# Stage B scan: pooled states regrouped into adjacent pairs, one GpSimd multiply by C per pair, with new per-unit sets, lag and ring sizes

A Trainium2 kernel in raw Bass, reviewed for correctness before it was run.

## The reference

~~~python
import numpy as np
import jax
import jax.numpy as jnp
def _softmax(x, axis=-1):
    return jax.nn.softmax(x, axis=axis)
def _gelu(x):
    return jax.nn.gelu(x, approximate=True)
def _silu(x):
    return jax.nn.silu(x)
def _sigmoid(x):
    return jax.nn.sigmoid(x)
def _layernorm(x, axis=-1, eps=1e-05):
    m = jnp.mean(x, axis=axis, keepdims=True)
    v = jnp.var(x, axis=axis, keepdims=True)
    return (x - m) / jnp.sqrt(v + eps)
def _scatter_add(tgt, idx, src, axis=0):
    return tgt.at[idx].add(src)
def _segment_sum(src, seg, n):
    return jax.ops.segment_sum(src, seg, n)
kernel_name = 'mk_prb_d1_jaxref_r4_49d362'
def setup_inputs(seed: int=0):
    np.random.seed(seed)
    _w = jnp.asarray
    def _L0_attn_setup():
        import jax, jax.numpy as jnp
        import numpy as np
        from functools import partial
        H = 512
        DI = 1024
        N = 16
        K = 4
        R = 128
        B = 2
        L = 256
        def _silu(v):
            return v * jax.nn.sigmoid(v)
        def _mamba_fwd(x, Win, Wconv, bconv, Wx, Wdt, bdt, Wout, A_log, D):
            sg = jax.lax.stop_gradient
            proj = jnp.einsum('blh,eh->bel', x, Win)
            hs, gate = (proj[:, :DI], proj[:, DI:])
            hs = jax.lax.conv_general_dilated(hs, Wconv, window_strides=(1,), padding=[(K - 1, 0)], dimension_numbers=('NCH', 'OIH', 'NCH'), feature_group_count=DI)
            hs = _silu(hs + bconv[None, :, None])
            ssm_p = jnp.einsum('bdl,pd->blp', hs, Wx)
            dt_in, Bm, Cm = (ssm_p[..., :R], ssm_p[..., R:R + N], ssm_p[..., R + N:])
            dt = jax.nn.softplus(jnp.einsum('blr,dr->bld', dt_in, Wdt) + bdt)
            dt = jnp.transpose(dt, (0, 2, 1))
            A = -jnp.exp(A_log)
            dA = jnp.exp(A[None, :, None, :] * dt[:, :, :, None])
            dBu = sg(dt[:, :, :, None] * Bm[:, None, :, :]) * hs[:, :, :, None]
            dA = sg(dA)
            Cm = sg(Cm)
            xs = (jnp.transpose(dA, (2, 0, 1, 3)), jnp.transpose(dBu, (2, 0, 1, 3)), jnp.transpose(Cm, (1, 0, 2)))
            h0 = jnp.zeros((x.shape[0], DI, N), jnp.float32)
            def step(h, inp):
                dA_t, dBu_t, C_t = inp
                h = dA_t * h + dBu_t
                y = jnp.einsum('bdn,bn->bd', h, C_t)
                return (h, y)
            _, ys = jax.lax.scan(step, h0, xs)
            y = jnp.transpose(ys, (1, 2, 0))
            y = y + hs * D[None, :, None]
            y = y * _silu(gate)
            y = y / 2.0 + sg(y / 2.0)
            return jnp.einsum('bdl,hd->blh', y, Wout)
        key = jax.random.key(seed)
        ks = jax.random.split(key, 10)
        s = 0.02
        return {'x': jax.random.normal(ks[0], (B, L, H), jnp.float32), 'Win': jax.random.normal(ks[1], (2 * DI, H), jnp.float32) * s, 'Wconv': jax.random.normal(ks[2], (DI, 1, K), jnp.float32) * 0.2, 'bconv': jax.random.normal(ks[3], (DI,), jnp.float32) * 0.1, 'Wx': jax.random.normal(ks[4], (R + 2 * N, DI), jnp.float32) * s, 'Wdt': jax.random.normal(ks[5], (DI, R), jnp.float32) * s, 'bdt': jax.random.normal(ks[6], (DI,), jnp.float32) * 0.1, 'Wout': jax.random.normal(ks[7], (H, DI), jnp.float32) * s, 'A_log': jnp.log(jnp.broadcast_to(jnp.arange(1, N + 1, dtype=jnp.float32), (DI, N))), 'D': jnp.ones((DI,), jnp.float32)}
    _L0_attn_in = _L0_attn_setup()
    def _L0_ffn_setup():
        import jax, jax.numpy as jnp
        import numpy as np
        BF16 = jnp.bfloat16
        E4M3 = jnp.float8_e4m3fn
        FEATURES = 512
        HIDDEN = 2048
        B, S = (4, 512)
        def _qdot(x, w, out_dtype=BF16):
            return jnp.dot(x.astype(E4M3), w.astype(E4M3), preferred_element_type=out_dtype)
        key = jax.random.key(seed)
        k1, k2, k3 = jax.random.split(key, 3)
        x = jax.random.normal(k1, (B, S, FEATURES), dtype=BF16)
        w_gating = jax.random.normal(k2, (2, FEATURES, HIDDEN), dtype=jnp.float32) / np.sqrt(FEATURES)
        w_linear = jax.random.normal(k3, (HIDDEN, FEATURES), dtype=jnp.float32) / np.sqrt(HIDDEN)
        return {'x': x, 'w_gating': w_gating, 'w_linear': w_linear}
    _L0_ffn_in = _L0_ffn_setup()
    _d = {'L0_attn_x': _L0_attn_in['x'], 'L0_attn_Win': _L0_attn_in['Win'], 'L0_attn_Wconv': _L0_attn_in['Wconv'], 'L0_attn_bconv': _L0_attn_in['bconv'], 'L0_attn_Wx': _L0_attn_in['Wx'], 'L0_attn_Wdt': _L0_attn_in['Wdt'], 'L0_attn_bdt': _L0_attn_in['bdt'], 'L0_attn_Wout': _L0_attn_in['Wout'], 'L0_attn_A_log': _L0_attn_in['A_log'], 'L0_attn_D': _L0_attn_in['D'], 'L0_ffn_w_gating': _L0_ffn_in['w_gating'], 'L0_ffn_w_linear': _L0_ffn_in['w_linear']}
    _x0 = _d['L0_attn_x']
    _d['L0_attn_x'] = jax.random.normal(jax.random.fold_in(jax.random.key(seed), 1), (4, 512, 512), dtype=_x0.dtype)
    del _x0
    return _d
def reference(L0_attn_x, L0_attn_Win, L0_attn_Wconv, L0_attn_bconv, L0_attn_Wx, L0_attn_Wdt, L0_attn_bdt, L0_attn_Wout, L0_attn_A_log, L0_attn_D, L0_ffn_w_gating, L0_ffn_w_linear):
    def _L0_attn_ref(x, Win, Wconv, bconv, Wx, Wdt, bdt, Wout, A_log, D):
        import jax, jax.numpy as jnp
        import numpy as np
        from functools import partial
        H = 512
        DI = 1024
        N = 16
        K = 4
        R = 128
        B = 2
        L = 256
        def _silu(v):
            return v * jax.nn.sigmoid(v)
        def _mamba_fwd(x, Win, Wconv, bconv, Wx, Wdt, bdt, Wout, A_log, D):
            sg = jax.lax.stop_gradient
            proj = jnp.einsum('blh,eh->bel', x, Win)
            hs, gate = (proj[:, :DI], proj[:, DI:])
            hs = jax.lax.conv_general_dilated(hs, Wconv, window_strides=(1,), padding=[(K - 1, 0)], dimension_numbers=('NCH', 'OIH', 'NCH'), feature_group_count=DI)
            hs = _silu(hs + bconv[None, :, None])
            ssm_p = jnp.einsum('bdl,pd->blp', hs, Wx)
            dt_in, Bm, Cm = (ssm_p[..., :R], ssm_p[..., R:R + N], ssm_p[..., R + N:])
            dt = jax.nn.softplus(jnp.einsum('blr,dr->bld', dt_in, Wdt) + bdt)
            dt = jnp.transpose(dt, (0, 2, 1))
            A = -jnp.exp(A_log)
            dA = jnp.exp(A[None, :, None, :] * dt[:, :, :, None])
            dBu = sg(dt[:, :, :, None] * Bm[:, None, :, :]) * hs[:, :, :, None]
            dA = sg(dA)
            Cm = sg(Cm)
            xs = (jnp.transpose(dA, (2, 0, 1, 3)), jnp.transpose(dBu, (2, 0, 1, 3)), jnp.transpose(Cm, (1, 0, 2)))
            h0 = jnp.zeros((x.shape[0], DI, N), jnp.float32)
            def step(h, inp):
                dA_t, dBu_t, C_t = inp
                h = dA_t * h + dBu_t
                y = jnp.einsum('bdn,bn->bd', h, C_t)
                return (h, y)
            _, ys = jax.lax.scan(step, h0, xs)
            y = jnp.transpose(ys, (1, 2, 0))
            y = y + hs * D[None, :, None]
            y = y * _silu(gate)
            y = y / 2.0 + sg(y / 2.0)
            return jnp.einsum('bdl,hd->blh', y, Wout)
        return _mamba_fwd(x, Win, Wconv, bconv, Wx, Wdt, bdt, Wout, A_log, D)
    def _L0_ffn_ref(x, w_gating, w_linear):
        import jax, jax.numpy as jnp
        import numpy as np
        BF16 = jnp.bfloat16
        E4M3 = jnp.float8_e4m3fn
        FEATURES = 512
        HIDDEN = 2048
        B, S = (4, 512)
        def _qdot(x, w, out_dtype=BF16):
            return jnp.dot(x.astype(E4M3), w.astype(E4M3), preferred_element_type=out_dtype)
        ff_gate = _qdot(x, w_gating[0])
        gate_value = jax.nn.gelu(ff_gate)
        ff1 = _qdot(x, w_gating[1])
        activations = gate_value * ff1
        outputs = _qdot(activations, w_linear)
        return outputs
    x = L0_attn_x
    xn = _layernorm(x, axis=-1)
    x = x + _L0_attn_ref(xn, L0_attn_Win, L0_attn_Wconv, L0_attn_bconv, L0_attn_Wx, L0_attn_Wdt, L0_attn_bdt, L0_attn_Wout, L0_attn_A_log, L0_attn_D) + _L0_ffn_ref(xn, L0_ffn_w_gating, L0_ffn_w_linear)
    return x
_drawn_inputs = setup_inputs
def setup_inputs(seed=0):
    import zlib
    import numpy as np
    out = dict(_drawn_inputs(seed))
    spreads = {'L0_attn_D': (1.0, 0.2)}
    factors = {}
    for name, (base, spread) in spreads.items():
        noise = np.random.default_rng([zlib.crc32(name.encode()), seed]).standard_normal(out[name].shape)
        drawn = base * np.exp(spread * noise) if base else spread * noise
        out[name] = jnp.asarray(drawn.astype(out[name].dtype))
    for name, factor in factors.items():
        out[name] = (out[name] * factor).astype(out[name].dtype)
    return out
~~~

## The kernel before

This version passed the check below.

Parts that the change does not touch are left out, as marked.

~~~python
from collections import namedtuple
from contextlib import ExitStack
import concourse.bass as bass
from concourse import mybir
F32 = mybir.dt.float32
F32R = mybir.dt.float32r
BF16 = mybir.dt.bfloat16
FP8 = mybir.dt.float8e4
U8 = mybir.dt.uint8
ALU = mybir.AluOpType
ACT = mybir.ActivationFunctionType
P = 128
B, L, H = 4, 512, 512
DI, N, TAPS, R = 1024, 16, 4, 128
HID = 2048
T = B * L
HT = H // P
LT = L // P
KU = DI // P
EPS = 1e-5
FP8_MAX = 240.0
Z_CAP = 30.0
C_TAP, C_BCONV, C_BDT, C_D, NCOL = 0, 4, 5, 6, 7
CHUNK = 2048
CHUNKS = (2 * H // P * HID + HID // P * H) // CHUNK
CHUNKS_PER_B = CHUNKS // B
NS = 2
G = N // NS
G_AHEAD = G - 2
G_PER_B = G_AHEAD // (B - 1)
SLOTS = 4
WINS = 4
DTS = 4
SWITCH, GATED, GELU, SKIP = 6, 7, 1, 12
DBUS = 8
FIVE, FOUR = (1, 4, 7, 9, 12), (1, 4, 8, 12)
POOLED = (FIVE,) * KU
POOL_LAG, PE_LAG = 3, 4
HPS, PRODS = 5, 8
EARLY = 6
class Ring:
    def __init__(self, states, size):
        self.size, self.order = size, [(k, n) for k in range(KU) for n in states[k]]
        self.total = len(self.order)
    def slot(self, k, n):
        return self.order.index((k, n)) % self.size
    def count(self, b, k, n):
        return b * self.total + self.order.index((k, n)) + 1
    def until(self, b, k, n=0):
        return b * self.total + sum(at < (k, n) for at in self.order)
    def slot_left(self, b, k, n):
        i = self.order.index((k, n))
        if i >= self.size:
            return b * self.total + i - self.size + 1 + self.total
        return b * self.total + max(j for j, at in enumerate(self.order) if j % self.size == i % self.size) + 1
OWN = tuple(tuple(n for n in range(N) if n not in POOLED[k]) for k in range(KU))
PROD, HP = Ring(OWN, PRODS), Ring(POOLED, HPS)
ADDED = [{n: [m for m in POOLED[k] if min(m + PE_LAG, N - 1) == n] for n in range(N)} for k in range(KU)]
BANKS = 2
HIDS = (3, 3, 3, 3, 4)
FFN_UNITS, MOST = len(HIDS), max(HIDS)
FFN, FFN_COPIED = (5, 5, 5, 5, 4), (10, 10, 10, 10, 8)
OUT_B, OUT_B_COPIED = (11, -3, -3, -3), {(1, 3): 0, (1, 8): 1, (2, 8): 2, (3, 8): 3}
GATE = (12, 11, 11, 11, 12, 12, 12, 3)
OUT_A_LIN = {4: (), 5: (("out_a", 0, -3), ("out_a", 1, 3), ("lin", 0, 6), ("lin", 1, 9)),
             6: (("out_a", 2, -3), ("out_a", 3, 4), ("lin", 2, 7)), 7: (("lin", 3, 6),)}
MADE = {group[:2]: k for k in OUT_A_LIN for group in OUT_A_LIN[k]}
OUT_A_COPIED = {(5, 8): 0, (5, 11): 1, (6, 8): 2, (6, 13): 3}
LIN_COPIED = {(5, 14): 0, (6, 1): 1, (6, 15): 2, (7, 14): 3}
GELU_USED, PORT_GIVEN = 4, 4
BACK = 4
MORE = {("out_a", 2): 5, ("out_a", 3): 6}
LAST = {8: ((1, 4),), 9: ((1, 5), (1, 6)), 11: ((0, 4), (0, 5)), 12: ((0, 6),), 13: ((2, 5),), 14: ((2, 6),), 15: ((3, 6),)}
StageA = namedtuple("StageA", "sync gpsimd vector scalar tensor all_stored")
StageB = namedtuple("StageB", "sync gpsimd vector scalar tensor head_start skip_term")
def build(nc, x, xT, win_hs, win_gate, wdt, wx, cols, alog, wffn, wout, outT):
    dram = [nc.dram_tensor(name, shape, dt, kind="Internal").ap() for name, shape, dt in (
        ("xnT_d", [B, P, HT * L], F32), ("xn8_d", [B, P, HT * L], U8), ("unit_d", [B * KU, P, 3 * L], F32),
        ("bc_d", [B, 2 * N, L], F32), ("w8_d", [CHUNKS, P, CHUNK], U8))]
    with ExitStack() as both:
        ident = both.enter_context(nc.sbuf_tensor("ident", [P, P], F32))
        neg_a = both.enter_context(nc.sbuf_tensor("neg_a", [P, KU, N], F32))
        skip = both.enter_context(nc.sbuf_tensor("skip", [P, KU, 1], F32))
        b_head = both.enter_context(nc.sbuf_tensor("b_head", [P, G_AHEAD * NS, L], F32))
        c_head = both.enter_context(nc.sbuf_tensor("c_head", [P, G_AHEAD * NS, L], F32))
        unit = both.enter_context(nc.sbuf_tensor("unit", [P, 2, 3, L], F32))
        b_head_loaded = both.enter_context(nc.semaphore("b_head_loaded"))
        c_loaded = [both.enter_context(nc.semaphore(f"c_loaded{g}")) for g in range(G)]
        unit_loaded = [both.enter_context(nc.semaphore(f"unit_loaded{i}")) for i in range(2)]
        ahead = b_head, c_head, unit, b_head_loaded, c_loaded, unit_loaded
        def sem(name):
            return both.enter_context(nc.semaphore(name))
        handed = namedtuple("Handed", "proj_ready conv_ready dt_ready stored")(
            sem("proj_ready"), sem("conv_ready"), sem("dt_ready"), sem("stored"))
        first = stage_a(nc, x, win_hs, wx, wdt, cols, alog, wffn, ident, neg_a, skip, ahead, dram, sem, handed)
        second = stage_b(nc, xT, win_gate, wout, outT, ident, neg_a, skip, ahead, dram, sem, handed)
        block = both.enter_context(nc.Block())
        @block.sync
        def _(sp):
            first.sync(sp)
            second.sync(sp, first.all_stored)
        @block.gpsimd
        def _(pool):
            first.gpsimd(pool, second.head_start)
            second.gpsimd(pool)
        @block.vector
        def _(dve):
            first.vector(dve)
            second.vector(dve)
        @block.scalar
        def _(act):
            first.scalar(act, second.skip_term)
            second.scalar(act)
        @block.tensor
        def _(pe):
            first.tensor(pe)
            second.tensor(pe)
def stage_a(nc, x, win_hs, wx, wdt, cols, alog, wffn, ident, neg_a, skip, ahead, dram, sem, handed):
    xnT_d, xn8_d, unit_d, bc_d, w8_d = dram
    b_head, c_head, unit, b_head_loaded, c_loaded, unit_loaded = ahead
    with ExitStack() as ctx:
        def sb(name, shape, dt=F32):
            return ctx.enter_context(nc.sbuf_tensor(name, shape, dt))
        def ps(name, shape):
            return ctx.enter_context(nc.psum_tensor(name, shape, F32))
        win_hi = sb("win_hi", [P, KU, HT * P], F32R)
        win_lo = sb("win_lo", [P, KU, HT * P], F32R)
        xnT_hi = sb("xnT_hi", [P, HT, L], F32R)
        xnT_lo = sb("xnT_lo", [P, HT, L], F32R)
        xnT = sb("xnT", [P, HT, L])
        xn8 = sb("xn8", [P, HT, L], U8)
        win_rest = sb("win_rest", [P, 2, HT * P])
        wx_hi = sb("wx_hi", [P, KU, R], F32R)
        wx_lo = sb("wx_lo", [P, KU, R], F32R)
        wbc = sb("wbc", [P, KU, 2, 2 * N], F32R)
        conv = sb("conv", [P, 2, L])
        hs_hi = sb("hs_hi", [P, 2, L], F32R)
        hs_lo = sb("hs_lo", [P, 2, L], F32R)
        x_rest = c_head
        stats = sb("stats", [P, LT, 6])
        moments = sb("moments", [P, LT, 2])
        vare, sd, rstd, newton = (sb(n, [P, LT]) for n in ("vare", "sd", "rstd", "newton"))
        cols_sb = sb("cols_sb", [P, KU, NCOL])
        unit_rows = unit[:, :, :, :].rearrange("p i w l -> p (i w) l")
        xn = unit_rows[:, 0:LT, :]
        win_sb = [unit_rows[:, LT, :], unit_rows[:, LT + 1, :], win_rest[:, 0, :], win_rest[:, 1, :]]
        wdt_sb = sb("wdt_sb", [P, DI])
        hs = sb("hs", [P, KU, L])
        dtin = sb("dtin", [P, L])
        bc = sb("bc", [2 * N, L])
        bc_low = sb("bc_low", [2 * N, L])
        soft = sb("soft", [P, 3, L])
        dt_du = sb("dt_du", [P, DTS, 2, L])
        wf = sb("wf", [P, CHUNK])
        wx_sb = wf[:, 0:KU * (R + 2 * N)].rearrange("p (k r) -> p k r", k=KU)
        w8 = sb("w8", [P, CHUNK], U8)
        tp = [ps(f"tp{i}", [P, L]) for i in range(2)]
        proj = [ps(f"proj{i}", [P, L]) for i in range(3)]
        dt_ps = ps("dt_ps", [P, L])
        bc_ps = ps("bc_ps", [P, L])
        z_bank = [ps("z_ps", [P, L]), dt_ps, bc_ps]
        ident_zero, ident_ready = sem("ident_zero"), sem("ident_ready")
        const_loaded, wdt_loaded = sem("const_loaded"), sem("wdt_loaded")
        alog_loaded, neg_a_ready = sem("alog_loaded"), sem("neg_a_ready")
        x_loaded, x_rest_loaded = sem("x_loaded"), sem("x_rest_loaded")
        var_ready, sd_ready = sem("var_ready"), sem("sd_ready")
        xn_ready, xn_used = sem("xn_ready"), sem("xn_used")
        tp_ready, xnT_ready, xnT_stored = sem("tp_ready"), sem("xnT_ready"), sem("xnT_stored")
        xn8_ready = sem("xn8_ready")
        xn8_stored = sem("xn8_stored")
        wf_loaded, w8_ready, w8_stored = sem("wf_loaded"), sem("w8_ready"), sem("w8_stored")
        win_loaded, win_split = [sem(f"win_loaded{i}") for i in range(WINS)], sem("win_split")
        win_hi_ready, wx_hi_ready, wx_split = sem("win_hi_ready"), sem("wx_hi_ready"), sem("wx_split")
        lo_ready = sem("lo_ready")
        hs_hi_ready, hs_lo_ready, ssm_summed = sem("hs_hi_ready"), sem("hs_lo_ready"), sem("ssm_summed")
        proj_ready, conv_ready, dt_ready = handed.proj_ready, handed.conv_ready, handed.dt_ready
        tap_ready, hs_ready = sem("tap_ready"), sem("hs_ready")
        hs_stored = [sem(f"hs_stored{i}") for i in range(2)]
        dtin_copied, bc_copied, bc_stored = sem("dtin_copied"), sem("bc_copied"), sem("bc_stored")
        bc_low_copied = sem("bc_low_copied")
        dt_mm, z_ready, exp_done, soft_ready = sem("dt_mm"), sem("z_ready"), sem("exp_done"), sem("soft_ready")
        du_ready = sem("du_ready")
        dt_du_stored = [sem(f"dt_du_stored{i}") for i in range(DTS)]
        dve_done = sem("dve_done")
        waited = sem("waited")
# ... lines 186 to 191 left out
        def sync_a(sp):
# ... lines 193 to 195 left out
            def load_x(b):
                tiles = x_rest[:, (b - 1) * LT:b * LT, :] if b else xn
                sp.dma_start(tiles, x[b * L:(b + 1) * L, :].rearrange("(t p) h -> p t h", p=P)
                             ).then_inc(x_rest_loaded if b else x_loaded, 16)
            def load_chunk(c):
# ... lines 201 to 274 left out
        def gpsimd_a(pool, head_start):
            nc.gpsimd.memset(ident[:, :], 0.0).then_inc(ident_zero, 1)
            pool.wait_ge(ident_zero, 1)
            nc.gpsimd.affine_select(out=ident[:, :], in_=ident[:, :], compare_op=ALU.not_equal, fill=1.0,
                                    base=0, pattern=[[-1, P]], channel_multiplier=1).then_inc(ident_ready, 1)
            for k in range(KU):
                pool.wait_ge(win_hi_ready, k + 1)
                nc.gpsimd.tensor_tensor(win_lo[:, k, :], win_sb[k % WINS], win_hi[:, k, :], ALU.subtract).then_inc(win_split, 1)
                if k == WINS:
                    pool.wait_ge(wx_hi_ready, 1)
                    nc.gpsimd.tensor_tensor(wx_lo[:, :, :], wx_sb[:, :, 0:R], wx_hi[:, :, :], ALU.subtract)
                    nc.gpsimd.tensor_tensor(wbc[:, :, 1, :], wx_sb[:, :, R:], wbc[:, :, 0, :], ALU.subtract).then_inc(wx_split, 1)
            def body(b, last):
                for k in range(KU):
                    pool.wait_ge(hs_hi_ready, b * KU + k + 1)
                    pool.wait_ge(ssm_summed, b * KU + k + 1)
                    nc.gpsimd.tensor_tensor(hs_lo[:, k % 2, :], hs[:, k, :], hs_hi[:, k % 2, :], ALU.subtract).then_inc(hs_lo_ready, 1)
                if last:
                    head_start(pool)
                for k in range(KU):
                    pool.wait_ge(dt_ready, b * KU + k + 1 + KU)
                    nc.gpsimd.tensor_tensor(dt_du[:, k % DTS, 1, :], dt_du[:, k % DTS, 0, :], hs[:, k, :], ALU.mult).then_inc(du_ready, 1)
            run_batches(pool, body)
        def vector_a(dve):
            LN_LINKS, CONV_LINKS = 7, TAPS - 2
# ... lines 300 to 313 left out
            def normalise(b, x_tile):
                dve.wait_ge(sd_ready, b + 1)
                link(nc.vector.reciprocal(rstd[:, :], sd[:, :]))
                link(nc.vector.tensor_tensor(newton[:, :], rstd[:, :], rstd[:, :], ALU.mult))
                link(nc.vector.tensor_tensor(newton[:, :], newton[:, :], vare[:, :], ALU.mult))
                link(nc.vector.tensor_scalar(newton[:, :], newton[:, :], -0.5, 1.5, ALU.mult, ALU.add))
                link(nc.vector.tensor_tensor(rstd[:, :], rstd[:, :], newton[:, :], ALU.mult))
                for t in range(LT):
                    ins = nc.vector.tensor_scalar(xn[:, t, :], x_tile(t), moments[:, t, 0:1], rstd[:, t:t + 1],
                                                  ALU.subtract, ALU.mult)
                ins.then_inc(xn_ready, 1)
            def low_tiles(b, first, last):
# ... lines 326 to 339 left out
            def convolve(b, k):
                dve.wait_ge(tap_ready, b * KU + k + 1)
                for back in range(1, TAPS):
                    ins = nc.vector.scalar_tensor_tensor(
                        out=conv[:, k % 2, back:L], in0=proj[k % 3][:, 0:L - back],
                        scalar=cols_sb[:, k, C_TAP + TAPS - 1 - back:C_TAP + TAPS - back],
                        in1=conv[:, k % 2, back:L], op0=ALU.mult, op1=ALU.add)
                    if back < TAPS - 1:
                        link(ins)
                ins.then_inc(conv_ready, 1)
            convolve(0, 0)
            dve.wait_ge(neg_a_ready, 1)
            nc.vector.tensor_scalar(neg_a[:, :, :], neg_a[:, :, :], -1.0, None, ALU.mult).then_inc(neg_a_ready, 1)
            dve.wait_ge(x_rest_loaded, 16 * (B - 1))
            def body(b, last):
# ... lines 355 to 576 left out
def stage_b(nc, xT, win_gate, wout, outT, ident, neg_a, skip, ahead, dram, sem, handed):
# ... lines 578 to 580 left out
    with ExitStack() as ctx:
        def sb(name, shape, dt=F32):
            return ctx.enter_context(nc.sbuf_tensor(name, shape, dt))
        def ps(name, shape):
            return ctx.enter_context(nc.psum_tensor(name, shape, F32))
        dbu = sb("dbu", [P, DBUS, L])
        prod = sb("prod", [P, PRODS, L])
        hp = sb("hp", [P, HPS, L])
        ident_bf = sb("ident_bf", [P, P], BF16)
        b_all = [b_head[:, g * NS:(g + 1) * NS, :] for g in range(G_AHEAD)]
        b_all += [sb(f"b_all{g}", [P, NS, L])[:, :, :] for g in range(G_AHEAD, G)]
        c_all = [c_head[:, g * NS:(g + 1) * NS, :] for g in range(G_AHEAD)]
        c_all += [sb(f"c_all{g}", [P, NS, L])[:, :, :] for g in range(G_AHEAD, G)]
        wgate = sb("wgate", [P, 2, HT * P])
        xnT = sb("xnT_b", [P, HT, L])
# ... lines 596 to 620 left out
        prod_ready, prod_used = sem("prod_ready"), sem("prod_used")
        hp_ready, hp_used = sem("hp_ready"), sem("hp_used")
        ident_bf_ready, skip_ready = sem("ident_bf_ready"), sem("skip_ready")
        y_t_ready, back_mm, y2_ready = sem("y_t_ready"), sem("back_mm"), sem("y2_ready")
# ... lines 625 to 643 left out
        def state_left(b, k, n):
            if n in POOLED[k]:
                return scanned, (b * KU + k) * N + n + 1
            return prod_ready, PROD.count(b, k, n)
# ... lines 648 to 659 left out
        def skip_term(act, b, k):
            act.wait_ge(unit_loaded[k % 2], unit_loads(b, k))
            nc.scalar.activation(unit[:, k % 2, 2, :], unit[:, k % 2, 2, :], ACT.Copy, scale=skip[:, k, 0:1]).then_inc(skip_ready, 1)
        def two_states(slot, n):
            twice = unit[:, slot, 1:2, :].broadcast_to([P, NS, L])
            return nc.gpsimd.tensor_tensor(dbu[:, n % DBUS:n % DBUS + NS, :], twice, b_all[n // NS], ALU.mult)
        def head_start(pool):
            pool.wait_ge(unit_loaded[0], unit_loads(0, 0))
# ... lines 668 to 674 left out
        def sync_b(sp, all_stored):
            def wait(semaphore, value):
                sp.wait_ge(semaphore, value)
                sp.sem_inc(waited, 1)
            def load_unit(u, slot):
                sp.dma_start(unit[:, slot, :, :].rearrange("p w l -> p (w l)"), row(unit_d, u)).then_inc(unit_loaded[slot], 16)
            def load_wgate(k):
                sp.dma_start(wgate[:, k % 2, :], win_gate[k]).then_inc(wgate_loaded[k % 2], 16)
# ... lines 683 to 686 left out
            def load_wffn(k):
                for j in range(HIDS[k]):
                    tile = sum(HIDS[:k]) + j
                    at = (k % 2 * MOST + j) * (CHUNK // 2)
                    sp.dma_start(w8_sb[:, at:at + CHUNK // 2],
                                 w8_d[tile // 2, :, tile % 2 * (CHUNK // 2):(tile % 2 + 1) * (CHUNK // 2)]).then_inc(wffn_loaded[k % 2], 16)
            def load_wlin():
                sp.dma_start(w8_sb[:, :].rearrange("p (c n) -> p c n", c=HID // P * H // CHUNK),
# ... lines 695 to 708 left out
            for g in range(G_AHEAD, G):
                load_states(0, g, b_all, 0, b_loaded)
                load_states(0, g, c_all, N, c_loaded)
            load_wgate(1)
            load_wffn(1)
# ... lines 714 to 717 left out
            def loads(b, k, opening):
# ... lines 719 to 729 left out
                    load_wffn(k + 1)
                if k == FFN_UNITS:
                    wait(ffn_mm, ffn_groups(b, k))
                    load_wlin()
                    if not last_batch:
                        load_xn8(b + 1)
                if k == KU - 1 and not last_batch:
                    for g in range(G):
                        wait(dbu_ready, u * N + (g + 1) * NS)
                        load_states(b + 1, g, b_all, 0, b_loaded)
                        wait(prod_ready, PROD.until(b, k, (g + 1) * NS))
                        wait(hp_ready, HP.until(b, k, (g + 1) * NS))
                        load_states(b + 1, g, c_all, N, c_loaded)
                        if g == 5:
                            wait(lin_mm, b * HT + HT)
                            load_wffn(0)
                            wait(gate_mm, u + 1)
                            load_xnT(b + 1)
            def outs(b, k):
                store_out(b - 1, k)
                wait(out_stored[k], b * 16)
                load_acc(b, k)
            for k in range(HT):
                loads(0, k, True)
            for b in range(B - 1):
                for k in range(HT, KU):
                    loads(b, k, False)
                for k in range(HT):
                    loads(b + 1, k, False)
                    outs(b + 1, k)
            for k in range(HT, KU):
                loads(B - 1, k, False)
            for h in range(HT):
                store_out(B - 1, h)
            for h in range(HT):
                wait(out_stored[h], 16 * B)
        def scalar_b(act):
            def sum_of(b, k):
                act.wait_ge(hp_used, HP.until(b, k + 1) + HP.total)
                nc.scalar.activation(y_t[:, :], yT[k % 2][:, :], ACT.Copy).then_inc(y_t_ready, 1)
            def body(b, k, opening):
                u = b * KU + k
                before = (k - 1) % KU
                first = opening and k == 0
                for n in range(N):
                    if n == GELU and 1 <= k <= FFN_UNITS:
                        act.wait_ge(ffn_copied, ffn_groups(b, k))
                        tiles = gate_bf[:, 0:HIDS[k - 1], :]
                        nc.scalar.activation(tiles, tiles, ACT.Gelu_apprx_tanh).then_inc(gelu_ready, 1)
                        nc.scalar.preload_act_table_set("natural_log_exp_and_others")
                    if n == SWITCH and first:
                        nc.scalar.activation(ident_bf[:, :], ident[:, :], ACT.Copy).then_inc(ident_bf_ready, 1)
                    if n == SWITCH and not first:
                        sum_of((u - 1) // KU, before)
                        act.wait_ge(gate_mm, u)
                        if not (opening and k == 1):
                            act.wait_ge(y2_ready, u - 1)
                        nc.scalar.activation(sg[:, :], mm[plan[(before, "gate", 0)][0]][:, :], ACT.Silu).then_inc(sg_ready, 1)
                        nc.scalar.preload_act_table_set("natural_log_exp_and_others")
                    if n == 0:
                        act.wait_ge(unit_loaded[k % 2], unit_loads(b, k))
                    if n == SKIP and not (b == B - 1 and k == KU - 1):
                        skip_term(act, b + (k + 1) // KU, (k + 1) % KU)
                    if n >= SLOTS:
                        act.wait_ge(*state_left(b, k, n - SLOTS))
                    elif not first:
                        act.wait_ge(*state_left((u - 1) // KU, before, n - SLOTS + N))
                    nc.scalar.activation(da[n % SLOTS][:, :], unit[:, k % 2, 0, :], ACT.Exp,
                                         scale=neg_a[:, k, n:n + 1]).then_inc(da_ready, 1)
                    if k < FFN_UNITS and 0 <= n - FFN_COPIED[k] < 2 * HIDS[k]:
                        at = n - FFN_COPIED[k]
                        if at == 0 and first:
                            act.wait_ge(handed.stored, 1)
                        if at == 0 and not first:
                            act.wait_ge(act8_ready, b * FFN_UNITS + k)
                        act.wait_ge(ffn_mm, ffn_groups(b, k) + at + 1)
                        nc.scalar.activation((gate_bf, up_bf)[at % 2][:, at // 2, :], mm[plan[(k, "ffn", at)][0]][:, :],
                                             ACT.Copy).then_inc(ffn_copied, 1)
                    if (k, n) in OUT_B_COPIED and not opening:
                        h = OUT_B_COPIED[k, n]
                        act.wait_ge(out_b_mm, b * HT + h + 1)
                        nc.scalar.activation(acc[:, h, :], mm[plan[(h, "out_b", h)][0]][:, :], ACT.Copy).then_inc(out_b_added, 1)
                    if (k, n) in OUT_A_COPIED:
                        h = OUT_A_COPIED[k, n]
                        act.wait_ge(out_a_mm, b * HT + h + 1)
                        nc.scalar.activation(acc[:, h, :], mm[plan[(MADE["out_a", h], "out_a", h)][0]][:, :], ACT.Copy).then_inc(out_a_added, 1)
                    if (k, n) in LIN_COPIED:
                        h = LIN_COPIED[k, n]
                        act.wait_ge(lin_mm, b * HT + h + 1)
                        act.wait_ge(out_b_mm, b * HT + HT)
                        nc.scalar.activation(ffn_bf[:, h, :], mm[plan[(MADE["lin", h], "lin", h)][0]][:, :], ACT.Copy).then_inc(lin_copied, 1)
            run_units(act, body)
            act.wait_ge(gate_mm, B * KU)
            act.wait_ge(y2_ready, B * KU - 1)
            nc.scalar.activation(sg[:, :], mm[plan[(KU - 1, "gate", 0)][0]][:, :], ACT.Silu).then_inc(sg_ready, 1)
            sum_of(B - 1, KU - 1)
        def gpsimd_b(pool):
            def make_dbu(b, k, n, opening):
                u = b * KU + k
                if n == 0:
                    pool.wait_ge(unit_loaded[k % 2], unit_loads(b, k))
                if k == 0 and n % NS == 0:
                    if n >= G_AHEAD * NS:
                        pool.wait_ge(b_loaded[n // NS], b * 16 + 16)
                    elif not opening:
                        pool.wait_ge(b_loaded[n // NS], b * 16)
                if not (opening and k == 0 and n < DBUS):
                    pool.wait_ge(scanned, u * N + n + NS - DBUS)
                two_states(k % 2, n).then_inc(dbu_ready, NS)
            def body(b, k, opening):
                u = b * KU + k
                for n in range(N):
                    if n % NS == 0 and not (opening and k == 0 and n < EARLY):
                        make_dbu(b, k, n, opening)
                    m = n - POOL_LAG
                    if m in POOLED[k]:
                        tile = hp[:, HP.slot(k, m), :]
                        if 1 <= k <= FFN_UNITS and m == PORT_GIVEN:
                            pool.wait_ge(act8_ready, b * FFN_UNITS + k)
                            pool.sem_inc(waited, 1)
                        pool.wait_ge(scanned, u * N + m + 1)
                        if k == 0 and (m % NS == 0 or m - 1 not in POOLED[k]):
                            pool.wait_ge(c_loaded[m // NS], b * 16 + 16)
                        nc.gpsimd.tensor_tensor(tile, tile, c_all[m // NS][:, m % NS, :], ALU.mult).then_inc(hp_ready, 1)
            run_units(pool, body)
        def vector_b(dve):
            def times_c(b, k, n):
                slot = PROD.slot(k, n)
                dve.wait_ge(scanned, (b * KU + k) * N + n + 1)
                dve.wait_ge(prod_used, PROD.slot_left(b, k, n))
                if k == 0 and (n % NS == 0 or n - 1 not in OWN[k]):
                    dve.wait_ge(c_loaded[n // NS], b * 16 + 16)
                nc.vector.tensor_tensor(prod[:, slot, :], da[n % SLOTS][:, :], c_all[n // NS][:, n % NS, :], ALU.mult).then_inc(prod_ready, 1)
            def gated(u, k):
                if u == 0:
                    dve.wait_ge(handed.stored, 1)
                dve.wait_ge(back_mm, u + 1)
                dve.wait_ge(sg_ready, u + 1)
                nc.vector.tensor_tensor(y2[:, k, :], yT[k % 2][:, :], sg[:, :], ALU.mult).then_inc(y2_ready, 1)
            def add_second_half(b, h, bank):
                dve.wait_ge(out_b_mm, b * HT + h + 1 + HT)
                dve.wait_ge(out_a_added, b * HT + h + 1)
                nc.vector.tensor_tensor(acc[:, h, :], bank[:, :], acc[:, h, :], ALU.add).then_inc(out_b_added, 1)
            def body(b, k, opening):
                u = b * KU + k
                first = opening and k == 0
                for n in range(N):
                    dve.wait_ge(da_ready, u * N + n + 1)
                    dve.wait_ge(dbu_ready, u * N + n + 1)
                    state = da[n % SLOTS][:, :]
                    if n in POOLED[k]:
                        dve.wait_ge(hp_used, HP.slot_left(b, k, n))
                        state = hp[:, HP.slot(k, n), :]
                    nc.vector.tensor_tensor_scan(state, da[n % SLOTS][:, :], dbu[:, n % DBUS, :], 0.0,
                                                 ALU.mult, ALU.add).then_inc(scanned, 1)
                    if n > 0 and n - 1 in OWN[k]:
                        times_c(b, k, n - 1)
                    elif n == 0 and k > 0:
                        times_c(b, k - 1, N - 1)
                    elif n == 0 and not opening:
                        times_c(b - 1, KU - 1, N - 1)
                    if 1 <= k <= FFN_UNITS and n == GELU_USED:
                        tiles = gate_bf[:, 0:HIDS[k - 1], :]
                        dve.wait_ge(gelu_ready, b * FFN_UNITS + k)
                        nc.vector.tensor_tensor(tiles, tiles, up_bf[:, 0:HIDS[k - 1], :], ALU.mult).then_inc(act_bf_ready, 1)
                        dve.wait_ge(act_bf_ready, b * FFN_UNITS + k)
                        dve.sem_inc(waited, 1)
                        nc.vector.tensor_scalar(act8[:, sum(HIDS[:k - 1]):sum(HIDS[:k]), :].bitcast(FP8), gate_bf[:, 0:HIDS[k - 1], :],
                                                FP8_MAX, -FP8_MAX, ALU.min, ALU.max, saturate=False).then_inc(act8_ready, 1)
                    if n == GATED and not first:
                        gated(u - 1, (k - 1) % KU)
            run_units(dve, body)
            times_c(B - 1, KU - 1, N - 1)
            gated(B * KU - 1, KU - 1)
            for h in range(HT):
                add_second_half(B - 1, h, last_banks[h])
        def tensor_b(pe):
            def back(u, k):
                pe.wait_ge(y_t_ready, u + 1)
                for t in range(LT):
                    ins = nc.tensor.transpose(yT[k % 2][:, t * P:(t + 1) * P], y_t[:, t * P:(t + 1) * P], ident[:, :])
                ins.then_inc(back_mm, 1)
            def project_out(bank, h, c, first, last=KU // 2 - 1):
                return nc.tensor.matmul(bank[:, :], wout_sb[:, c, h * P:(h + 1) * P], y2[:, c, :],
                                        start=(c == first), stop=(c == last))
            def begin_with(bank, h):
                nc.tensor.matmul(bank[:, :], ident[:, :], acc[:, h, :], start=True, stop=False)
            def add_ffn(bank, b, h):
                pe.wait_ge(ident_bf_ready, 1)
                pe.wait_ge(lin_copied, b * HT + h + 1)
                return nc.tensor.matmul(bank[:, :], ident_bf[:, :], ffn_bf[:, h, :], start=False, stop=True)
            def take_bank(b, k, group, opening):
                bank, befores = plan[(k,) + group]
                for i, ((kb, name, at), wrapped) in enumerate(befores):
                    if not (opening and (wrapped or name == "out_b")) and not (i and name == "out_b"):
                        pe.wait_ge(*bank_read(b - 1 if wrapped else b, kb, name, at))
                    if name != "out_b" and not (opening and wrapped):
                        break
                return mm[bank]
            group_bank = {}
            def beside(b, k, piece, opening):
                name, h, c = piece
                if name == "out_b" and opening:
                    return
                if name == "ffn":
                    j, s = divmod(h, 2)
                    if h == 0:
                        pe.wait_ge(wffn_loaded[k % 2], wffn_loads(b, k))
                        if k == 0:
                            pe.wait_ge(xn8_loaded, b * 16 + 16)
                    bank = take_bank(b, k, (name, h), opening)
                    pe.sem_inc(waited, 1)
                    for f in range(HT):
                        ins = nc.tensor.matmul(bank[:, :], wffn[:, k % 2, j, f, s, :].bitcast(FP8), xn8[:, f, :].bitcast(FP8),
                                               start=(f == 0), stop=(f == HT - 1))
                    ins.then_inc(ffn_mm, 1)
                    return
                if c == 0:
                    group_bank[name] = take_bank(b, k, (name, h), opening)
                bank = group_bank[name]
                if name == "gate":
                    if c == 0:
                        pe.wait_ge(wgate_loaded[k % 2], unit_loads(b, k))
                        if k == 0:
                            pe.wait_ge(xnT_loaded, b * 16 + 16)
                    ins = nc.tensor.matmul(bank[:, :], wgate[:, k % 2, c * P:(c + 1) * P], xnT[:, c, :],
                                           start=(c == 0), stop=(c == 3))
                    done = gate_mm
                elif name == "lin":
                    if c == 0:
                        pe.wait_ge(wlin_loaded, b * 16 + 16)
                        pe.wait_ge(act8_ready, b * FFN_UNITS + FFN_UNITS)
                        pe.sem_inc(waited, 1)
                    for i in range(4 * c, 4 * c + 4):
                        ins = nc.tensor.matmul(bank[:, :], wlin[:, i, h * P:(h + 1) * P].bitcast(FP8), act8[:, i, :].bitcast(FP8),
                                               start=(i == 0), stop=(i == HID // P - 1))
                    done = lin_mm
                elif name == "out_a":
                    if c == 0:
# ... lines 969 to 1008 left out
            def body(b, k, opening):
# ... lines 1010 to 1022 left out
                for n, pieces in enumerate(after):
                    if n in OWN[k]:
                        pe.wait_ge(prod_ready, PROD.count(b, k, n))
                        add_state(k, prod[:, PROD.slot(k, n), :], False).then_inc(prod_used, 1)
                    for m in ADDED[k][n]:
                        pe.wait_ge(hp_ready, HP.count(b, k, m))
                        add_state(k, hp[:, HP.slot(k, m), :], m == POOLED[k][-1]).then_inc(hp_used, 1)
                    if n == BACK and not first:
                        back(u - 1, (k - 1) % KU)
# ... lines 1032 to 1035 left out
            pe.sem_inc(prod_used, PROD.total)
            pe.sem_inc(hp_used, HP.total)
            pe.sem_inc(out_b_mm, HT)
            pe.sem_inc(out_b_added, HT)
# ... lines 1040 to 1046 left out
def kernel(L0_attn_x, L0_attn_Win, L0_attn_Wconv, L0_attn_bconv, L0_attn_Wx, L0_attn_Wdt, L0_attn_bdt,
# ... lines 1048 to 1072 left out
    args = [nc.dram_tensor(name, a.shape, mybir.dt.from_np(a.dtype), kind="ExternalInput").ap() for name, a in arrays.items()]
    outT = nc.dram_tensor("out", (H, T), F32, kind="ExternalOutput").ap()
# ... lines 1075 to 1078 left out
~~~

## The change

The GpSimd share of the `h * C` products is regrouped so that pooled states come in adjacent even/odd pairs, and one `tensor_tensor` over `[P, NS, L]` replaces two single-state multiplies. Units pool six or four states according to `POOLED`, so the load on VectorE and GpSimd stays near the former five per unit while GpSimd issues fewer instructions. `HPS` grows to six so that a pair always lies in neighbouring slots. `PE_LAG` grows to five to give the paired product time to arrive, and `PORT_GIVEN` moves to the odd state that now triggers the multiply.

~~~diff
--- before.py
+++ after.py
@@ -32,12 +32,12 @@
 WINS = 4
 DTS = 4
 SWITCH, GATED, GELU, SKIP = 6, 7, 1, 12
 DBUS = 8
-FIVE, FOUR = (1, 4, 7, 9, 12), (1, 4, 8, 12)
-POOLED = (FIVE,) * KU
-POOL_LAG, PE_LAG = 3, 4
-HPS, PRODS = 5, 8
+SIX, FOUR = (2, 3, 6, 7, 10, 11), (2, 3, 8, 9)
+POOLED = (SIX, FOUR, SIX, FOUR, SIX, FOUR, SIX, SIX)
+POOL_LAG, PE_LAG = 3, 5
+HPS, PRODS = 6, 8
 EARLY = 6
 class Ring:
     def __init__(self, states, size):
         self.size, self.order = size, [(k, n) for k in range(KU) for n in states[k]]
@@ -66,9 +66,9 @@
              6: (("out_a", 2, -3), ("out_a", 3, 4), ("lin", 2, 7)), 7: (("lin", 3, 6),)}
 MADE = {group[:2]: k for k in OUT_A_LIN for group in OUT_A_LIN[k]}
 OUT_A_COPIED = {(5, 8): 0, (5, 11): 1, (6, 8): 2, (6, 13): 3}
 LIN_COPIED = {(5, 14): 0, (6, 1): 1, (6, 15): 2, (7, 14): 3}
-GELU_USED, PORT_GIVEN = 4, 4
+GELU_USED, PORT_GIVEN = 4, 3
 BACK = 4
 MORE = {("out_a", 2): 5, ("out_a", 3): 6}
 LAST = {8: ((1, 4),), 9: ((1, 5), (1, 6)), 11: ((0, 4), (0, 5)), 12: ((0, 6),), 13: ((2, 5),), 14: ((2, 6),), 15: ((3, 6),)}
 StageA = namedtuple("StageA", "sync gpsimd vector scalar tensor all_stored")
@@ -841,17 +841,18 @@
                 for n in range(N):
                     if n % NS == 0 and not (opening and k == 0 and n < EARLY):
                         make_dbu(b, k, n, opening)
                     m = n - POOL_LAG
-                    if m in POOLED[k]:
-                        tile = hp[:, HP.slot(k, m), :]
+                    if m in POOLED[k] and m % NS == NS - 1:
+                        slot = HP.slot(k, m - 1)
+                        tiles = hp[:, slot:slot + NS, :]
                         if 1 <= k <= FFN_UNITS and m == PORT_GIVEN:
                             pool.wait_ge(act8_ready, b * FFN_UNITS + k)
                             pool.sem_inc(waited, 1)
                         pool.wait_ge(scanned, u * N + m + 1)
-                        if k == 0 and (m % NS == 0 or m - 1 not in POOLED[k]):
+                        if k == 0:
                             pool.wait_ge(c_loaded[m // NS], b * 16 + 16)
-                        nc.gpsimd.tensor_tensor(tile, tile, c_all[m // NS][:, m % NS, :], ALU.mult).then_inc(hp_ready, 1)
+                        nc.gpsimd.tensor_tensor(tiles, tiles, c_all[m // NS], ALU.mult).then_inc(hp_ready, NS)
             run_units(pool, body)
         def vector_b(dve):
             def times_c(b, k, n):
                 slot = PROD.slot(k, n)
~~~

## The check

The check is the build for the chip, then a run in the instruction-level simulator with its race detector on. The run must end, and the outputs must be finite and agree with the reference within bounds. The ways it can end:

A. it passes
B. a data race: two accesses to the same memory (SBUF, PSUM or DRAM) that nothing orders, a PSUM bank conflict among them
C. a semaphore race: a wait that different increments can meet, or an increment or clear that is not ordered with a wait and can change what the wait sees
D. deadlock or hang: instructions wait on each other for ever, whether the build finds the cycle, the simulator stops, or the run times out
E. NaN or inf turns up in an output or on the way
F. wrong values: finite, but they differ from the reference by more than the check allows
G. a read of memory that was never written or still holds another tile's data, or an access out of bounds
H. the build refuses the kernel: no space, an operand or instruction that the hardware rules do not allow, or a check of the builder such as low-precision accumulation
I. the chip stops the program with an error

## The review, before the run

**Pair addressing.** `HP.total` is 5·6 + 3·4 = 42, a multiple of 6. Every unit contributes an even count, so `HP.slot(k, m - 1)` is even and `slot:slot + NS` never wraps. The pairs (2,3), (6,7), (8,9) and (10,11) match groups 1, 3, 4 and 5 of `c_all[m // NS]`. The largest m is 11, so the last multiply falls at n = 14. Safe.

**hp ring.** A DVE scan waits `HP.slot_left`, six entries back. Pool waits `scanned, u * N + m + 1`, which covers both states of the pair. PE waits `HP.count`, and `then_inc(hp_ready, NS)` adds two per pair. Over a batch there are 42 increments for 42 reads. Safe.

**prod ring.** `PROD.total` is now 86, no longer a multiple of 8. The `slot_left` branch for i < size takes the last j in the same slot. Slots 0..5 wait for entries 80..85 of the previous batch, and slots 6 and 7 wait for 78 and 79. For example, (b+1, 0, 0) waits for (7, 8). All of these come earlier in PE order, so there is less slack but no cycle.

**C loads.** The pooled sets now differ between units, while `c_loaded` is waited on only at k = 0.
- At k = 1 DVE reads groups 3 and 5, which only Pool waited for. It is ordered through Pool's later `dbu_ready`.
- At k = 1 Pool reads group 4, which only DVE waited for. It is ordered through DVE's later `scanned`.
- Reloads wait on `PROD.until` and `HP.until`, whose counts include all earlier units.

**PORT_GIVEN = 3.** Pool waits `act8_ready` at its n = 6. DVE raises it at n = 4, needing of Pool's work in this unit only dbu 0..5, which are already made. No deadlock.

**SBUF.** hp grows by 2 KiB per partition. The visible buffers plus likely sizes for the hidden ones come near the roughly 208 KiB usable. This is a small build risk.

**Accumulation into `yT` and its reader (least trust).** ACT evacuates the sum after one wait: `act.wait_ge(hp_used, HP.until(b, k + 1) + HP.total)`. That is valid only if the unit's last pooled matmul is also its last matmul into `yT[k % 2]`. PE places pooled states by `min(m + PE_LAG, N - 1)` and adds `prod` before `ADDED[k][n]` within a step.
- Before: the last pooled state was 12, min(16, 15) = 15, added after prod 15. The wait covered everything.
- Now, SIX: state 11 gives min(16, 15) = 15. Still last.
- Now, FOUR: state 9 gives 9 + 5 = 14. At n = 15, `if n in OWN[k]` still issues `add_state(k, prod[...], False)`.

So in units 1, 3 and 5, `hp_used` reaches ACT's target at step 14 while PE has yet to accumulate state 15 into the same bank. The flag `m == POOLED[k][-1]` also closes the group one matmul early.

Something else could still order ACT behind that matmul, so the other paths need checking.
- Before `sum_of` at n = 6 of the next unit, ACT waits on `prod_ready` up to (k+1, 1). That shows the product for (k, 15) was made, not that PE consumed it.
- DVE's `prod_used` waits reach only eight entries back. (k+1, 1) implies only (k, 7) used, and (k, 15) is implied only from (k+1, 13).
- The `gate_mm` wait follows the copy.
- `GELU` waits on ACT's own `ffn_copied`.
- `LIN_COPIED` at (6, 1) needs a lin group that starts at step 8 of unit 5, apparently finished well before step 15.

No visible line orders ACT's `Copy` of `yT[k % 2]` with PE's matmul of state 15. PE writing a PSUM bank that ScalarE may be reading is a race in that bank. The Trainium skill's PSUM page says that hardware raises an error rather than arbitrating there. If the copy came early, state 15 would also be missing from y. The first occurrence is batch 0, unit 1, read in unit 2.

Chances: A 7, B 79, C 2, D 2, E 1, F 4, G 1, H 3, I 1.

Forecast: B

## The result

The version failed with a data race.

~~~text
PsumBankConflict: PSUM bank conflict (core 0): Activation READ(yT1) and the earlier PE WRITE(yT1) both use PSUM bank 5, partitions 0-31, and nothing orders them: the earlier instruction is PE instruction #836 and engine Activation is only synchronized with PE instructions through #832. Two engines may not access one 2048-byte PSUM bank within the same 32-partition quadrant at the same time, reads included and whether or not their bytes overlap (here partitions 0-127 on PE and 0-127 on Activation): the bank is one single-ported RAM per partition and the hardware does not arbitrate. On trn2 the NEFF runs to completion and NRT reports TRAINIUM_NC_ERROR_TYPE_PSUM_COLLISION (NRT_EXEC_COMPLETED_WITH_ERR, code 1004), a colliding read can return corrupted data and a colliding Activation or DVE write is mostly dropped; measured for every pairing of a PE write, an Activation read or write and a DVE read or write in one block, clean across quadrants and across banks. Order the two with a semaphore wait, or put them on different banks. (neuron-cc's scheduler fences such pairs, in a pass concourse does not run; Tile serializes the accesses to each PSUM bank.)
Prior Instruction I-8302 :  PE Matmult out=[dt.float32@yT1_set+384:[[512, 128], [1, 128]]] in=[dt.float32@ident_set:[[128, 128], [1, 128]], dt.float32@prod_set+2944:[[4096, 128], [1, 128]]] start_tensor_calc=False stop_tensor_calc=False is_transpose=True tile_size=(128, 128) tile_position=(0, 0)  update:S[prod_used]++1
Current Instruction I-5951 : ACT Activation wait:S[hp_used]>=52 out=[dt.float32@y_t_set:[[512, 128], [1, 512]]] in=[dt.float32@yT1_set:[[512, 128], [1, 512]], 0, 1, 0] func=ActivationFunctionType.Copy  update:S[y_t_ready]++1
~~~

## The repair

A later version passed the same check. Against the failing version:

~~~diff
--- before.py
+++ after.py
@@ -27,19 +27,19 @@
 NS = 2
 G = N // NS
 G_AHEAD = G - 2
 G_PER_B = G_AHEAD // (B - 1)
 SLOTS = 4
 WINS = 4
 DTS = 4
 SWITCH, GATED, GELU, SKIP = 6, 7, 1, 12
 DBUS = 8
-SIX, FOUR = (2, 3, 6, 7, 10, 11), (2, 3, 8, 9)
+SIX, FOUR = (2, 3, 6, 7, 10, 11), (2, 3, 10, 11)
 POOLED = (SIX, FOUR, SIX, FOUR, SIX, FOUR, SIX, SIX)
 POOL_LAG, PE_LAG = 3, 5
 HPS, PRODS = 6, 8
 EARLY = 6
 class Ring:
     def __init__(self, states, size):
         self.size, self.order = size, [(k, n) for k in range(KU) for n in states[k]]
         self.total = len(self.order)
     def slot(self, k, n):
~~~

## Why

The fault is a completion signal that no longer marks the last write. ACT reads the finished sum of a unit in `sum_of`, after a single wait:

`act.wait_ge(hp_used, HP.until(b, k + 1) + HP.total)`

That counts only pooled states. It is enough only if PE adds the last pooled state after every `prod` state of the unit. PE places a pooled state m at step `min(m + PE_LAG, N - 1)`, and within a step it adds `prod` first, then `ADDED[k][n]`.

- Before the change, the last pooled state was 12. min(12 + 4, 15) = 15, so its add came after that of state 15.
- With SIX, the last is 11. min(11 + 5, 15) = 15, so the order still holds.
- With `FOUR = (2, 3, 8, 9)`, the last is 9. 9 + 5 = 14, so `hp_used` reaches its target at step 14. State 15 is not pooled, so step 15 still adds it from `prod`.

The message fits batch 0, unit 1. `HP.total` is 5·6 + 3·4 = 42 and `HP.until(0, 2)` is 6 + 4 = 10, which gives `S[hp_used]>=52`. Unit 1 accumulates in `yT[1]`.

The PE operand is `prod_set+2944`, which is 5·512 + 384: slot 5, last 128 columns. Unit 0 owns ten states and unit 1 twelve, so unit 1 has PROD entries 10 to 21. Slot 5 holds entries 13 (state 5) and 21 (state 15). State 5 is added before pooled state 9, so the unordered write is state 15.

The gap from #832 to #836 suits one state added in four 128-column pieces, though the body of `add_state` is not printed. `stop_tensor_calc=False` on that write agrees with `m == POOLED[k][-1]` having closed the group on state 9.

Nothing else orders ACT behind that write. ACT's earlier waits show that the product of state 15 was made, not that PE added it. The `gate_mm` wait comes after `sum_of`.

The repair is one line: `FOUR = (2, 3, 10, 11)`. The last pooled state is now 11, and states 10 and 11 both fall on step 15, after `prod` 15. The increment to 52 then sits on the unit's last add into `yT1`. The counts do not change: four pooled states, `HP.total` 42, even-aligned pairs. This is a real cure, because ACT now waits for the true last writer, and the stop flag falls on the last add again.

The paired multiply, `then_inc(hp_ready, NS)`, `HPS` and `PORT_GIVEN` have nothing to do with the fault, and the repair leaves them alone. The repair also leaves the wait in `sum_of` as it was, so the condition on where `POOLED[k]` ends stays unwritten.

The evidence does not settle whether the read would have come early enough to give wrong sums. Units 3 and 5 have the same arithmetic, but the run stopped at unit 1. Other cures, such as a wait on `prod_used` in `sum_of`, are not run.

## On a chip

Yes, whenever PE lags enough for its add of state 15 to overlap or follow the read. The Trainium skill's PSUM page says such an overlap raises a collision error, that the run completes with status 1004, and that the read can return wrong data; by the code, a read before the add would also leave state 15 out of y. How often PE lags that far was not run.

## The review in hindsight

The review forecast B and had the cause. The deciding step was to ask which matmul is the last into `yT[k % 2]` and to work `min(m + PE_LAG, N - 1)` for both sets: SIX gives 15, while FOUR gives 9 + 5 = 14 with the `prod` add of state 15 still to come.

It then tried other paths that might have ordered ACT: `prod_ready`, the eight-entry reach of `prod_used`, `gate_mm`, the gelu copies and the lin copy. It named batch 0, unit 1 as the first occurrence, and the tool's 52 and slot 5 match that.

It also said the stop flag would close the group one matmul early, and the message prints `stop_tensor_calc=False` on the late write. There is no real flaw on the path to the fault.

## What to carry to other kernels

When a consumer waits on the count of one stream as a stand-in for "all of it is done", find the last writer of the buffer again after every change to the tables that order the streams. Work the placement out for each distinct set: here one set of the two kept the order and the other broke it. On a PSUM accumulator, check that the awaited increment sits on the last matmul into the bank or on a later matmul, and that the stop flag sits on the last matmul into the bank. A wait that shows an operand was produced does not show that PE has consumed it.
